# A change to a kernel

A Trainium2 kernel in raw Bass. Each change is traced through the code before it is run; then its result is given, and at the end why.

## The inputs

From the reference program:

~~~python
kernel_name = 'mk_audio_tower_d2_tok_aud1d256_r4_918fa2'
~~~

The reference program's inputs, by name, type and shape:

~~~text
x: float32 [128, 8192]
L0_tok_w1: float32 [16, 2, 3]
L0_tok_b1: float32 [16]
L0_tok_g1: float32 [16]
L0_tok_be1: float32 [16]
L0_tok_m1: float32 [16]
L0_tok_v1: float32 [16]
L0_tok_w2: float32 [64, 16, 3]
L0_tok_b2: float32 [64]
L0_tok_g2: float32 [64]
L0_tok_be2: float32 [64]
L0_tok_m2: float32 [64]
L0_tok_v2: float32 [64]
L0_tok_wq: float32 [8, 64]
L0_tok_bq: float32 [8]
L0_tok_wk: float32 [8, 64]
L0_tok_bk: float32 [8]
L0_tok_wv: float32 [64, 64]
L0_tok_bv: float32 [64]
L0_tok_gamma: float32 []
L0_tok_w3: float32 [128, 64, 4]
L0_tok_b3: float32 [128]
L0_tok_g3: float32 [128]
L0_tok_be3: float32 [128]
L0_tok_m3: float32 [128]
L0_tok_v3: float32 [128]
L0_attn_wqv_w: float32 [1536, 64]
L0_attn_wqv_b: float32 [1536]
L0_attn_wk: float32 [8, 64]
L0_attn_fanin_w: float32 [64, 64]
L0_attn_fanin_b: float32 [64]
L0_ffn_route_id: int32 [64]
L0_ffn_Wi: float32 [128, 64]
L0_ffn_bi: float32 [128]
L0_ffn_Wr: float32 [2, 16, 128, 128]
L0_ffn_br: float32 [2, 16, 128]
L0_ffn_Ws: float32 [2, 1, 128, 128]
L0_ffn_bs: float32 [2, 1, 128]
L0_ffn_Wo: float32 [64, 128]
L0_ffn_bo: float32 [64]
L1_attn_Wq: float32 [64, 512]
L1_attn_bq: float32 [512]
L1_attn_Wk: float32 [64, 512]
L1_attn_bk: float32 [512]
L1_attn_Wv: float32 [64, 512]
L1_attn_bv: float32 [512]
L1_attn_Wu: float32 [512, 64]
L1_attn_bu: float32 [64]
L1_ffn_router_w: float32 [8, 64]
L1_ffn_w1: float32 [8, 64, 64]
L1_ffn_b1: float32 [8, 64]
L1_ffn_w2: float32 [8, 64, 64]
L1_ffn_b2: float32 [8, 64]
~~~

## The kernel

This version passes the check below. Parts that the changes do not touch are left out, as marked.

~~~python
from collections import namedtuple
from contextlib import ExitStack
import concourse.bass as bass
from concourse import mybir
F32 = mybir.dt.float32
I32 = mybir.dt.int32
ALU = mybir.AluOpType
ACT = mybir.ActivationFunctionType
AX = mybir.AxisListType
P = 128
SAMPLES = 128
PAIRS = SAMPLES // 2
TOK = 128
D = 64
HEADS = 8
HID = 128
LAYERS = 2
ROUTES = 16
EXPERTS = 8
GROUP = 8
GROUPS = SAMPLES // GROUP
GP = GROUP // 2
# ... lines 23 to 30 left out
class Part:
    def __init__(self, nc, ctx, name):
        self.nc, self.ctx, self.name, self.mine = nc, ctx, name, []
    def sb(self, name, shape, dt=F32):
        return self.ctx.enter_context(self.nc.sbuf_tensor(f"{self.name}_{name}", shape, dt))
    def sem(self, name):
        s = self.ctx.enter_context(self.nc.semaphore(f"{self.name}_{name}"))
        self.mine.append(s)
        return s
    def sems(self, names):
        return named(**{n: self.sem(n) for n in names.split()})
# ... lines 42 to 47 left out
def spread(ap, axis, size):
    a = ap.unsqueeze(axis)
    shape = list(a.shape)
    shape[axis] = size
    return a.broadcast_to(shape)
def layer_norm_start(dve, nc, n, src, b, s):
    nc.vector.tensor_reduce(b.sum[:], src, AX.X, ALU.add).then_inc(s.ln_sum, 1)
    dve.wait_ge(s.ln_sum, n + 1)
    nc.vector.scalar_tensor_tensor(out=b.xc[:], in0=spread(b.sum[:], 2, D), scalar=-1.0 / D, in1=src,
                                   op0=ALU.mult, op1=ALU.add).then_inc(s.ln_centred, 1)
    dve.wait_ge(s.ln_centred, n + 1)
    nc.vector.tensor_tensor(b.sq[:], b.xc[:], b.xc[:], ALU.mult).then_inc(s.ln_squared, 1)
    dve.wait_ge(s.ln_squared, n + 1)
    nc.vector.tensor_reduce(b.var[:], b.sq[:], AX.X, ALU.add).then_inc(s.ln_sumsq, 1)
    dve.wait_ge(s.ln_sumsq, n + 1)
    nc.vector.tensor_scalar(b.var[:], b.var[:], 1.0 / D, EPS, ALU.mult, ALU.add).then_inc(s.ln_var, 1)
def layer_norm_end(dve, nc, n, b, s):
    dve.wait_ge(s.ln_root, n + 1)
    nc.vector.tensor_tensor(b.xn[:], b.xc[:], spread(b.rstd[:], 2, D), ALU.mult).then_inc(s.ln_done, 1)
def layer_norm_root(pool, nc, n, b, s):
    pool.wait_ge(s.ln_var, n + 1)
    nc.gpsimd.tensor_tensor(b.rstd[:], b.var[:], b.minus_half[:], ALU.pow).then_inc(s.ln_root, 1)
LN_SEMS = "ln_sum ln_centred ln_squared ln_sumsq ln_var ln_root ln_done half_set "
def layer_norm_buffers(part, ns):
    return named(sum=part.sb("ln_sum", [P, ns]), var=part.sb("ln_var", [P, ns]),
                           rstd=part.sb("ln_rstd", [P, ns]), minus_half=part.sb("ln_minus_half", [P, ns]),
                           xc=part.sb("ln_xc", [P, ns, D]), sq=part.sb("ln_sq", [P, ns, D]),
                           xn=part.sb("ln_xn", [P, ns, D]))
def tokenise(nc, A, h, PS):
    with ExitStack() as ctx:
# ... lines 78 to 83 left out
        wv = p.sb("wv", [P, P])
        bqk = p.sb("bqk", [40, 2])
        bv = p.sb("bv", [P, P])
        gamma = p.sb("gamma", [P, 1])
        ident = p.sb("ident", [P, P])
        cols = p.sb("cols", [P, 5, 3])
# ... lines 90 to 94 left out
        warm = p.sb("warm", [P, 1])
# ... lines 96 to 105 left out
        nmax = p.sb("nmax", [P, 2 * GP])
# ... lines 107 to 121 left out
        with nc.Block() as block:
            @block.sync
            def _(sp):
# ... lines 125 to 127 left out
                with sp.Fori(0, TURNS) as i:
                    for j in range(2):
                        n = 2 * i + j
                        sp.wait_ge(x_used[j], i)
                        rows = A.x_rows[bass.ds(n * 16, 16), :]
# ... lines 133 to 202 left out
            def _(act):
# ... lines 204 to 206 left out
                with act.Fori(0, TURNS) as i:
                    for j in range(2):
# ... lines 209 to 219 left out
                        nc.scalar.activation(q[:].rearrange("p a b -> p (a b)"), PS[0:40, 4, :], ACT.Identity,
                                             bias=bqk[:, 0:1]).then_inc(s.q, 1)
# ... lines 222 to 310 left out
    return bass.AP(tensor=a.tensor, offset=a.offset, ap=[[pstep, pn], [TOK + 2, HH], [ROWS, KEYS], [1, 2]])
def l1_attention(nc, A, h, PS):
    with ExitStack() as ctx:
        p = Part(nc, ctx, "l1")
        wq = p.sb("wq", [P, HEADS, P])
        wv = p.sb("wv", [P, 2 * HEADS * D])
        bv = p.sb("bv", [P, 2 * HEADS * D])
        fan = p.sb("fan", [P, P])
        fan_b = p.sb("fan_b", [P, P])
        ident = p.sb("ident", [P, P])
# ... lines 321 to 328 left out
        warm = p.sb("warm", [P, 1])
        ln = layer_norm_buffers(p, 2)
        xT = p.sb("xT", [P, 2, TOK])
        nxT = p.sb("nxT", [P, 2, TOK])
        xpad = p.sb("xpad", [P, 2, 2, TOK])
# ... lines 334 to 353 left out
        o_psum = [p.sem(f"o_psum{m}") for m in range(2)]
# ... lines 355 to 363 left out
        def run(eng, steps):
            steps(None, (0, 0, 0), (1, 1, 0))
            with eng.Fori(0, PAIRS // 2 - 1) as i:
                steps((2 * i, 0, i), (2 * i + 1, 1, i), (2 * i + 2, 0, i + 1))
                steps((2 * i + 1, 1, i), (2 * i + 2, 0, i + 1), (2 * i + 3, 1, i + 1))
            k = PAIRS // 2 - 1
            steps((2 * k, 0, k), (2 * k + 1, 1, k), None)
            steps((2 * k + 1, 1, k), None, None)
        with nc.Block() as block:
# ... lines 373 to 386 left out
            def _(dve):
                dve.wait_ge(s.weights, 16 * len(loads))
                dve.wait_ge(s.zeroed, 3)
                step = 0
# ... lines 391 to 414 left out
                for b in range(2):
                    rows = slice(64 * b, 64 * b + 64)
# ... lines 417 to 423 left out
                def normalise_1(n):
                    hp = h[:, bass.ds(n * 2, 2), :]
                    layer_norm_start(dve, nc, n, hp, ln, s)
                def normalise_2(n):
# ... lines 428 to 430 left out
                    hp = h[:, bass.ds(n * 2, 2), :]
# ... lines 432 to 483 left out
                def add_up(n):
# ... lines 485 to 487 left out
                    hp = h[:, bass.ds(n * 2, 2), :]
                    nc.vector.tensor_tensor(hp, hp, z[:].rearrange("p (b w) -> p b w", b=2), ALU.add)\
                        .then_inc(s.added, 1)
                def step(at, prev, this, nxt):
                    g, m = at // QUADS, at % QUADS
                    if prev and at == 1:
                        take_logits(*prev, KGROUPS - 2)
                    if prev and at == 5:
                        take_logits(*prev, KGROUPS - 1)
                    if this and at >= 9 and m == 1:
                        take_logits(*this, g - 2)
                    if this and at == 1:
                        take_xterm(this[0], this[1])
                    if this and at == 3:
                        take_v(this[0], this[1], 0)
                    if this and at == 6:
                        take_v(this[0], this[1], 1)
                    if nxt and at == 4:
                        normalise_1(nxt[0])
                    if nxt and at == 8:
                        normalise_2(nxt[0])
                    if prev and at == 11:
                        take_eT(prev[0], 0)
                    if prev and at == 16:
                        take_eT(prev[0], 1)
                    if prev and at == 22:
                        gate(*prev)
                    if prev and at == 25:
                        add_up(prev[0])
                    if nxt and at == 27:
                        take_x(nxt[0], nxt[1])
                    if nxt and at == 29:
                        take_q(nxt[0], nxt[1])
                    if this:
                        n, j, _ = this
                        mine = [c for c in range(4) if 4 * m + c in VECTOR_TILES]
                        dve.wait_ge(used[m], n * KGROUPS + g)
                        for c in mine:
                            key = g * KEYS + 4 * c + m
                            nc.vector.tensor_scalar(tiles[:, 4 * m + c, :], qs[:, j, :], xT[:, j, key:key + 1], 0.0,
                                                    ALU.subtract, ALU.max).then_inc(s.tile_vector, 1)
# ... lines 529 to 536 left out
            def _(act):
# ... lines 538 to 558 left out
                def step(at, prev, this, nxt):
                    g, m = at // QUADS, at % QUADS
                    if prev and at in (0, 4, 8):
                        exponentials(*prev, KGROUPS - 3 + g)
                    if this and at >= 12 and m == 0:
                        exponentials(*this, g - 3)
                    if prev and at in (14, 19):
                        take_a(prev[0], prev[1], (at - 14) // 5)
                    if prev and at == 21:
                        gate_exp(*prev)
                    if nxt and at == 31:
                        take_qterm(nxt[0], nxt[1])
                    if this:
                        n, j, _ = this
                        if at == 0:
                            act.wait_ge(s.x, n + 1)
                            act.wait_ge(s.q, n + 1)
                        mine = [c for c in range(4) if 4 * m + c in SCALAR_TILES]
                        act.wait_ge(used[m], n * KGROUPS + g)
                        for c in mine:
                            key = g * KEYS + 4 * c + m
                            nc.scalar.activation(tiles[:, 4 * m + c, :], qs[:, j, :], ACT.Relu,
                                                 bias=nxT[:, j, key:key + 1]).then_inc(s.tile_scalar, 1)
# ... lines 582 to 584 left out
            def _(pe):
# ... lines 586 to 662 left out
                def attend(n, j):
# ... lines 664 to 674 left out
                    mm.then_inc(o_psum[j], 1)
# ... lines 676 to 678 left out
                def step(at, prev, this, nxt):
                    g, m = at // QUADS, at % QUADS
                    if prev and at == 3:
                        transpose_logits(*prev, KGROUPS - 1)
                    if this and at >= 7 and m == 3:
                        transpose_logits(*this, g - 1)
                    if this and at == 1:
                        make_v(this[0], this[1], 1)
                    if prev and at in (6, 11):
                        transpose_e(prev[0], prev[1], (at - 6) // 5)
                    if prev and at in (9, 14):
                        transpose_back(prev[0], (at - 9) // 5)
                    if prev and at == 16:
                        attend(prev[0], prev[1])
                    if prev and at == 20:
                        fan_in(prev[0])
                    if nxt and at == 22:
                        if not prev:
                            pe.wait_ge(s.v, 2 * this[0] + 2)
                        make_x(nxt[0])
                    if nxt and at == 24:
                        if prev:
                            pe.wait_ge(s.z, prev[0] + 1)
                        make_q(nxt[0], nxt[1])
                    if nxt and at == 26:
                        make_qterm(nxt[0], nxt[1])
                    if nxt and at == 28:
                        make_xterm(nxt[0], nxt[1])
                    if nxt and at == 30:
                        make_v(nxt[0], nxt[1], 0)
                    if this:
                        quad(this[0], g, m)
# ... lines 711 to 717 left out
def routed_layers(nc, A, h, PS):
    with ExitStack() as ctx:
# ... lines 720 to 726 left out
        ident = p.sb("ident", [P, P])
# ... lines 728 to 732 left out
        warm = p.sb("warm", [P, 1])
        ln = layer_norm_buffers(p, GROUP)
        xT = p.sb("xT", [P, GP, TOK])
        hid = p.sb("hid", [P, LAYERS + 1, GP, 2, TOK])
        own = p.sb("own", [P, LAYERS, GP, HID + 1])
        res = p.sb("res", [P, GROUP, D])
        s = p.sems(LN_SEMS + "weights ids ones shared residual route_steps route warm xT_psum xT h0_psum "
                   "h0 own o_psum o added")
        hl_psum = [p.sem(f"layer_psum{m}") for m in range(LAYERS)]
        hl = [p.sem(f"layer{m}") for m in range(LAYERS)]
        loads = [(wi[:], A.rt_wi), (wr[:, :, 0:ROUTES, :], A.rt_wr), (ws[:], A.rt_ws), (wo[:], A.rt_wo),
                 (bi[:], A.rt_bi), (bo[:], A.rt_bo), (ident[:], A.ident), (ids[:], A.route_id)]
        with nc.Block() as block:
            @block.sync
            def _(sp):
                for dst, src in loads:
                    sp.dma_start(dst, src).then_inc(s.weights, 16)
            @block.gpsimd
            def _(pool):
                nc.gpsimd.memset(ln.minus_half[:], -0.5).then_inc(s.half_set, 1)
# ... lines 753 to 755 left out
                with pool.Fori(0, GROUPS) as n:
# ... lines 757 to 759 left out
                    for g in range(GP):
                        r = pool.value_load(route[0:1, bass.ds(n * GP + g, 1)], min_val=0, max_val=ROUTES)
                        last = nc.gpsimd.tensor_copy(own[:, :, g, :], wr[:, :, bass.ds(r, 1), :].rearrange(
                            "p l o c -> p (l o) c"))
                        last.then_inc(s.own, 1)
            @block.vector
            def _(dve):
                dve.wait_ge(s.weights, 16 * len(loads))
# ... lines 768 to 778 left out
                nc.vector.tensor_tensor(m1[:], m1[:], m2[:], ALU.mult).then_inc(s.route_steps, 1)
                nc.vector.tensor_scalar(idf[:], idf[:], -float(ROUTES), None, ALU.add).then_inc(s.route_steps, 1)
                dve.wait_ge(s.route_steps, 5)
                nc.vector.tensor_tensor(idf[:], idf[:], m1[:], ALU.mult).then_inc(s.route_steps, 1)
                dve.wait_ge(s.route_steps, 6)
                nc.vector.tensor_scalar(route[:], idf[:], float(ROUTES), None, ALU.add).then_inc(s.route, 1)
                with dve.Fori(0, GROUPS) as n:
                    hg = h[:, bass.ds(n * GROUP, GROUP), :]
                    layer_norm_start(dve, nc, n, hg, ln, s)
                    layer_norm_end(dve, nc, n, ln, s)
                    dve.wait_ge(s.xT_psum, n + 1)
                    nc.vector.tensor_copy(xT[:].rearrange("p a b -> p (a b)"), PS[:, 0, :]).then_inc(s.xT, 1)
                    dve.wait_ge(s.o_psum, n + 1)
                    nc.vector.tensor_tensor(res[:], PS[:, 7, :].rearrange("p (a b) -> p a b", a=GROUP),
                                            spread(bo[:], 1, GROUP), ALU.add).then_inc(s.o, 1)
                    dve.wait_ge(s.o, n + 1)
                    nc.vector.tensor_tensor(hg, hg, res[:], ALU.add).then_inc(s.added, 1)
            @block.scalar
            def _(act):
                act.wait_ge(s.weights, 16 * len(loads))
                nc.scalar.activation(warm[:], bi[:], ACT.Relu).then_inc(s.warm, 1)
                with act.Fori(0, GROUPS) as n:
                    act.wait_ge(s.h0_psum, n + 1)
                    for b in range(2):
                        nc.scalar.activation(hid[:, 0, :, b, :], PS[:, 1 + b, :].rearrange("p (g t) -> p g t", g=GP),
                                             ACT.Relu, bias=bi[:]).then_inc(s.h0, 1)
                    for l in range(LAYERS):
                        for g in range(GP):
                            act.wait_ge(hl_psum[l], GP * n + g // 2 * 2 + 2)
                            nc.scalar.activation(hid[:, l + 1, g], PS[:, 3 + 2 * l + g // 2, (g % 2) * 256:(g % 2) * 256 + 256]
                                                 .rearrange("p (b t) -> p b t", b=2), ACT.Relu,
                                                 bias=own[:, l, g, HID:HID + 1]).then_inc(hl[l], 1)
            @block.tensor
            def _(pe):
                pe.wait_ge(s.weights, 16 * len(loads))
                with pe.Fori(0, GROUPS) as n:
                    pe.wait_ge(s.ln_done, n + 1)
                    for g in range(GP):
                        mm = nc.tensor.transpose(PS[:, 0, g * P:(g + 1) * P],
                                                 ln.xn[:, 2 * g:2 * g + 2, :].rearrange("p b w -> p (b w)"), ident[:])
                    mm.then_inc(s.xT_psum, 1)
                    pe.wait_ge(s.xT, n + 1)
                    for b in range(2):
                        mm = nc.tensor.matmul(PS[:, 1 + b, :], wi[64 * b:64 * b + 64, :],
                                              xT[64 * b:64 * b + 64].rearrange("p a b -> p (a b)"), start=True, stop=True)
                    mm.then_inc(s.h0_psum, 1)
                    pe.wait_ge(s.own, GP * n + GP)
                    for l in range(LAYERS):
                        for g in range(GP):
                            if l == 0:
                                pe.wait_ge(s.h0, 2 * n + 2)
                            else:
                                pe.wait_ge(hl[l - 1], GP * n + g + 1)
                            nc.tensor.matmul(PS[:, 3 + 2 * l + g // 2, (g % 2) * 256:(g % 2) * 256 + 256],
                                             own[:, l, g, 0:HID], hid[:, l, g].rearrange("p b t -> p (b t)"),
                                             start=True, stop=True).then_inc(hl_psum[l], 1)
                    for g in range(GP):
                        pe.wait_ge(hl[LAYERS - 1], GP * n + g + 1)
                        for b in range(2):
                            mm = nc.tensor.matmul(PS[:, 7, (2 * g + b) * D:(2 * g + b + 1) * D], hid[:, LAYERS, g, b, :],
                                                  wo[:], start=True, stop=True)
# ... lines 840 to 878 stand in the diff
                for dst, src in loads:
                    sp.dma_start(dst, src).then_inc(s.weights, 16)
# ... lines 881 to 1026 stand in the diff
        p = Part(nc, ctx, "ex")
        EP = EXPERTS // 2
        rw = p.sb("rw", [P, EXPERTS])
        w1 = p.sb("w1", [P, EP, P])
        w2 = p.sb("w2", [P, EP, D])
        b1 = p.sb("b1", [P, EP])
        b2 = p.sb("b2", [1, 2, 2 * EP * D])
        ones = p.sb("ones", [1, P])
        ident = p.sb("ident", [P, P])
        earlier = p.sb("earlier", [P, EXPERTS, EXPERTS])
        warm = p.sb("warm", [P, 1])
        ln = layer_norm_buffers(p, GROUP)
        xall = p.sb("xall", [P, SAMPLES, D])
        weight = p.sb("weight", [P, SAMPLES, EXPERTS])
        xT = p.sb("xT", [P, GP, TOK])
        prob = p.sb("prob", [P, GP, 2, EXPERTS])
        stat = p.sb("stat", [P, GROUP])
        above = p.sb("above", [P, GROUP, EXPERTS, EXPERTS])
# ... lines 1045 to 1048 left out
        hid = p.sb("hid", [P, 2, EP, GP * TOK])
        part = p.sb("part", [P, 2, EXPERTS, D])
        acc = p.sb("acc", [P, GROUP, D])
        res = p.sb("res", [P, GROUP, D])
        s = p.sems(LN_SEMS + "weights warm x_kept xT_psum xT logit_psum r0 r1 r2 r3 r_exp r4 r5 r6 above tie rank0 rank "
                   "sel r7 r8 r9 weight x_copied wg xT2_psum xT2 y_psum scaled part_sum res out")
        hid_psum = [p.sem(f"hid_psum{m}") for m in range(4)]
        hid_done = [p.sem(f"hid{m}") for m in range(4)]
        loads = [(rw[:], A.ex_rw), (w1[:], A.ex_w1), (w2[:], A.ex_w2), (b1[:], A.ex_b1), (b2[:], A.ex_b2),
                 (ones[:], A.ones), (ident[:], A.ident), (earlier[:], A.earlier)]
        with nc.Block() as block:
            @block.sync
            def _(sp):
                for dst, src in loads:
                    sp.dma_start(dst, src).then_inc(s.weights, 16)
            @block.gpsimd
            def _(pool):
                nc.gpsimd.memset(ln.minus_half[:], -0.5).then_inc(s.half_set, 1)
# ... lines 1067 to 1070 left out
            def _(dve):
                dve.wait_ge(s.weights, 16 * len(loads))
                with dve.Fori(0, GROUPS) as n:
                    hg = h[:, bass.ds(n * GROUP, GROUP), :]
                    layer_norm_start(dve, nc, n, hg, ln, s)
                    layer_norm_end(dve, nc, n, ln, s)
                    dve.wait_ge(s.ln_done, n + 1)
                    nc.vector.tensor_copy(xall[:, bass.ds(n * GROUP, GROUP), :], ln.xn[:])
                    nc.vector.tensor_tensor(hg, hg, ln.xn[:], ALU.add).then_inc(s.x_kept, 1)
                    dve.wait_ge(s.xT_psum, n + 1)
                    nc.vector.tensor_copy(xT[:].rearrange("p a b -> p (a b)"), PS[:, 0, :]).then_inc(s.xT, 1)
# ... lines 1082 to 1087 left out
                    nc.vector.tensor_reduce(stat[:], pv, AX.X, ALU.max, negate=True).then_inc(s.r1, 1)
                    dve.wait_ge(s.r1, n + 1)
                    nc.vector.tensor_tensor(pv, pv, spread(stat[:], 2, EXPERTS), ALU.add).then_inc(s.r2, 1)
                    dve.wait_ge(s.r_exp, n + 1)
                    nc.vector.tensor_reduce(stat[:], pv, AX.X, ALU.add).then_inc(s.r3, 1)
                    dve.wait_ge(s.r3, n + 1)
                    nc.vector.reciprocal(stat[:], stat[:]).then_inc(s.r4, 1)
                    dve.wait_ge(s.r4, n + 1)
                    nc.vector.tensor_tensor(pv, pv, spread(stat[:], 2, EXPERTS), ALU.mult).then_inc(s.r5, 1)
                    dve.wait_ge(s.r5, n + 1)
                    own, other = spread(pv, 3, EXPERTS), spread(pv, 2, EXPERTS)
                    nc.vector.tensor_tensor(above[:], other, own, ALU.is_gt).then_inc(s.above, 1)
                    nc.vector.tensor_tensor(tie[:], other, own, ALU.is_equal).then_inc(s.tie, 1)
# ... lines 1101 to 1103 left out
                    nc.vector.tensor_tensor(tv, tv, spread(ev, 1, GROUP), ALU.mult).then_inc(s.rank0, 1)
# ... lines 1105 to 1108 left out
                    nc.vector.tensor_reduce(rank[:], tie[:], AX.X, ALU.add).then_inc(s.rank, 1)
                    dve.wait_ge(s.rank, n + 1)
                    nc.vector.scalar_tensor_tensor(out=rank[:], in0=rank[:], scalar=2.0, in1=pv, op0=ALU.is_lt,
                                                   op1=ALU.mult).then_inc(s.sel, 1)
                    dve.wait_ge(s.sel, n + 1)
                    nc.vector.tensor_reduce(stat[:], rank[:], AX.X, ALU.add).then_inc(s.r7, 1)
# ... lines 1115 to 1117 left out
                    nc.vector.reciprocal(stat[:], stat[:]).then_inc(s.r9, 1)
                    dve.wait_ge(s.r9, n + 1)
                    nc.vector.tensor_tensor(weight[:, bass.ds(n * GROUP, GROUP), :], rank[:],
                                            spread(stat[:], 2, EXPERTS), ALU.mult).then_inc(s.weight, 1)
            @block.scalar
            def _(act):
                act.wait_ge(s.weights, 16 * len(loads))
                nc.scalar.activation(warm[:], b1[:, 0:1], ACT.Exp).then_inc(s.warm, 1)
                with act.Fori(0, GROUPS) as n:
                    act.wait_ge(s.r2, n + 1)
                    nc.scalar.activation(prob[:], prob[:], ACT.Exp).then_inc(s.r_exp, 1)
            @block.tensor
            def _(pe):
                pe.wait_ge(s.weights, 16 * len(loads))
                with pe.Fori(0, GROUPS) as n:
                    pe.wait_ge(s.ln_done, n + 1)
# ... lines 1134 to 1136 left out
                    mm.then_inc(s.xT_psum, 1)
                    pe.wait_ge(s.xT, n + 1)
                    for g in range(GP):
                        for b in range(2):
                            rows = slice(64 * b, 64 * b + 64)
# ... lines 1142 to 1145 left out
        with nc.Block() as block:
            @block.sync
            def _(sp):
                with sp.Fori(0, GROUPS) as n:
                    sp.wait_ge(s.res, n + 1)
                    sp.dma_start(out_v[:, bass.ds(n * GROUP, GROUP), :], res[:]).then_inc(s.out, 16)
                sp.wait_ge(s.out, 16 * GROUPS)
            @block.gpsimd
            def _(pool):
                with pool.Fori(0, GROUPS) as n:
                    pool.wait_ge(s.xT2_psum, n)
                    nc.gpsimd.tensor_copy(xs[:], xall[:, bass.ds(n * GROUP, GROUP), :]).then_inc(s.x_copied, 1)
                    pool.wait_ge(s.scaled, 2 * GP * n)
                    nc.gpsimd.tensor_copy(wg[:], weight[:, bass.ds(n * GROUP, GROUP), :]).then_inc(s.wg, 1)
            @block.vector
            def _(dve):
                with dve.Fori(0, GROUPS) as n:
                    dve.wait_ge(s.xT2_psum, n + 1)
                    nc.vector.tensor_copy(xT[:].rearrange("p a b -> p (a b)"), PS[:, 0, :]).then_inc(s.xT2, 1)
                    dve.wait_ge(s.wg, n + 1)
                    for g in range(GP):
                        for a in range(2):
# ... lines 1168 to 1172 left out
                            nc.vector.tensor_tensor(part[:, :, a * EP:(a + 1) * EP, :],
                                                    PS[:, 5 + a, :].rearrange("p (b e d) -> p b e d", b=2, d=D),
                                                    spread(w, 3, D), ALU.mult).then_inc(s.scaled, 1)
                        dve.wait_ge(s.scaled, 2 * (n * GP + g) + 2)
                        nc.vector.tensor_reduce(acc[:, 2 * g:2 * g + 2, :], part[:].rearrange("p b e d -> p b d e"),
                                                AX.X, ALU.add).then_inc(s.part_sum, 1)
                    dve.wait_ge(s.part_sum, (n + 1) * GP)
                    dve.wait_ge(s.out, 16 * n)
                    nc.vector.tensor_tensor(res[:], h[:, bass.ds(n * GROUP, GROUP), :], acc[:], ALU.add)\
                        .then_inc(s.res, 1)
            @block.scalar
            def _(act):
                nc.scalar.activation(warm[:], b1[:, 0:1], ACT.Gelu).then_inc(s.warm, 1)
# ... lines 1186 to 1193 left out
            def _(pe):
                with pe.Fori(0, GROUPS) as n:
# ... lines 1196 to 1209 left out
                    for g in range(GP):
# ... lines 1211 to 1213 left out
                        for b in range(2):
                            for e in range(EP):
                                for a in range(2):
                                    rows = slice(64 * a, 64 * a + 64)
# ... lines 1218 to 1229 left out
def _columns(np, *vectors):
    return np.stack([np.tile(v, P // v.shape[0]) for v in vectors], axis=1)
def _layouts(np, I):
# ... lines 1233 to 1256 left out
    bqk = np.zeros((40, 2), f)
# ... lines 1258 to 1264 left out
    wqv = I["L0_attn_wqv_w"]
    q = wqv[0:HEADS * D].reshape(HEADS, D, D).transpose(2, 0, 1)
    wq = np.zeros((2, D, HEADS, 2, D), f)
    fan = np.zeros((2, D, 2, D), f)
    for b in range(2):
        wq[b, :, :, b, :] = q
        fan[b, :, b, :] = I["L0_attn_fanin_w"].T
    out["l1_wq"] = wq.reshape(P, HEADS, P)
    out["l1_wv"] = np.tile(wqv[HEADS * D:].T, (2, 1))
    out["l1_bv"] = np.broadcast_to(I["L0_attn_wqv_b"][HEADS * D:], (P, 2 * HEADS * D))
    out["l1_bq"] = np.tile(I["L0_attn_wqv_b"][0:HEADS * D].reshape(HEADS, D).T, (2, 1))
    out["wk_rows"] = np.broadcast_to(I["L0_attn_wk"].reshape(HEADS * D), (P, HEADS * D))
    out["wk_cols"] = np.tile(I["L0_attn_wk"].T, (2, 1))
    out["fan_w"] = fan.reshape(P, P)
    out["fan_b"] = np.broadcast_to(np.tile(I["L0_attn_fanin_b"], 2), (P, P))
    out["own_key"] = (np.arange(P)[:, None] // ROWS == np.arange(KEYS)[None, :]).astype(f)
    out["rt_wi"] = np.tile(I["L0_ffn_Wi"].T, (2, 1))
    out["rt_bi"] = I["L0_ffn_bi"][:, None]
    out["rt_wr"] = np.concatenate([I["L0_ffn_Wr"].transpose(3, 0, 1, 2), I["L0_ffn_br"].transpose(2, 0, 1)[..., None]], axis=3)
    out["rt_ws"] = np.concatenate([I["L0_ffn_Ws"][:, 0].transpose(2, 0, 1), I["L0_ffn_bs"][:, 0].T[..., None]], axis=2)
    out["rt_wo"] = I["L0_ffn_Wo"].T
    out["rt_bo"] = np.broadcast_to(I["L0_ffn_bo"], (P, D))
    out["route_id"] = I["L0_ffn_route_id"].reshape(1, PAIRS)
    out["ca_wqk"] = np.tile(np.stack([I["L1_attn_Wq"], I["L1_attn_Wk"]], axis=1), (2, 1, 1))
    out["ca_wv"] = np.tile(I["L1_attn_Wv"], (2, 1))
# ... lines 1290 to 1296 stand in the diff
    out["ex_rw"] = np.tile(I["L1_ffn_router_w"].T, (2, 1))
    out["ex_w1"] = np.tile(w1.transpose(2, 0, 1, 3).reshape(D, EXPERTS // 2, P), (2, 1, 1))
    out["ex_w2"] = I["L1_ffn_w2"].reshape(EXPERTS // 2, P, D).transpose(1, 0, 2)
    out["ex_b1"] = I["L1_ffn_b1"].reshape(EXPERTS // 2, P).T
    b2 = I["L1_ffn_b2"].reshape(EXPERTS // 2, 2, D).transpose(1, 0, 2).reshape(1, 2, 1, EXPERTS // 2 * D)
    out["ex_b2"] = np.broadcast_to(b2, (1, 2, 2, EXPERTS // 2 * D)).reshape(1, 2, EXPERTS * D)
    out["ones"] = np.ones((1, P), f)
    out["earlier"] = np.broadcast_to(np.tril(np.ones((EXPERTS, EXPERTS), f), -1), (P, EXPERTS, EXPERTS))
    return {n: np.ascontiguousarray(a) for n, a in out.items()}
def kernel(**inputs):
    import numpy as _np
    import concourse.bacc as _bacc
    from concourse import mybir as _mybir
    from concourse.bass_utils import run_bass_kernel_spmd as _run
    nc = _bacc.Bacc("TRN2", target_bir_lowering=False, num_devices=1)
    laid = _layouts(_np, {n: _np.asarray(a) for n, a in inputs.items()})
    arrays, aps = {}, {}
# ... lines 1314 to 1316 left out
    aps["out"] = nc.dram_tensor("out_dram", (SAMPLES, TOK, D), _mybir.dt.float32, kind="ExternalOutput").ap()
# ... lines 1318 to 1320 left out
~~~

## The check

Each version is built for the chip and then run in the instruction-level simulator with its race detector on. The run must end, and the outputs must be finite and agree with the reference within bounds. A version can fail by a data race, a semaphore race, a deadlock, NaN or inf, wrong values, a read of memory that it has not written, or a refusal by the build. The simulator fills memory that was never written with NaN and refuses most reads of bytes that still belong to an earlier tile. The race detector takes semaphore waits and drains, with what follows from them, as order. Queue order serves between TensorE's matmuls and transposes, except in the row-tile case below; on another engine it does not order a compute instruction's write after an earlier compute instruction's read, whatever the distance. It also counts as data races, when nothing orders them, two engines on one PSUM bank and 32-partition quadrant, reads included; two matmuls from different row tiles of one tiling mode into one bank and quadrant; and two Pool instructions in which different Q7 cores both read or both write the same 16 partitions, the cores being counted from each operand's start partition. A wait on an engine's compute instruction covers its earlier compute instructions. Most reads of SBUF or PSUM bytes last written under another tensor's name are refused, padding included.

## Change 1, to the kernel above

~~~diff
--- before.py
+++ after.py
@@ -840,39 +840,55 @@
                     mm.then_inc(s.o_psum, 1)
         p.end()
 MASKED = -1e30
+CG = 4
+CGROUPS = SAMPLES // CG
+HPAIRS = HEADS // 2
+def count(value):
+    return max(value, 0) if isinstance(value, int) else value
 def causal_attention(nc, A, h, PS):
     with ExitStack() as ctx:
         p = Part(nc, ctx, "ca")
-        HPAIRS = HEADS // 2
         wqk = p.sb("wqk", [P, 2, HEADS * D])
         wv = p.sb("wv", [P, HEADS * D])
         wu = p.sb("wu", [P, HPAIRS, D])
         bqk = p.sb("bqk", [P, 2, HPAIRS])
         bv = p.sb("bv", [P, HEADS * D])
-        bu = p.sb("bu", [P, D])
+        bu = p.sb("bu", [P, 1])
         ident = p.sb("ident", [P, P])
         mask = p.sb("mask", [P, TOK])
         later = p.sb("later", [P, 1])
         warm = p.sb("warm", [P, 1])
-        ln = layer_norm_buffers(p, GROUP)
-        xT = p.sb("xT", [P, GP, TOK])
-        qk = p.sb("qk", [P, 2, HPAIRS, 2, GP * TOK])
-        v = p.sb("v", [P, GROUP, HEADS * D])
+        ln = layer_norm_buffers(p, CG)
+        xpad = p.sb("xpad", [P, 2, CG // 2, 2, TOK])
+        q = p.sb("q", [P, 2, HPAIRS, CG, TOK])
+        kpad = p.sb("kpad", [P, 2, HPAIRS, CG, 2, TOK])
+        v = p.sb("v", [P, 2, CG, HEADS * D])
         sc = p.sb("sc", [P, 2, HEADS, TOK])
-        nmax = p.sb("nmax", [P, HEADS])
+        nmax = p.sb("nmax", [P, 2, HEADS])
         pr = p.sb("pr", [P, 2, HEADS, TOK])
-        tot = p.sb("tot", [P, HEADS])
-        prT = p.sb("prT", [P, 2, HEADS, TOK])
-        out = p.sb("out", [P, 2, HEADS * D])
-        outT = p.sb("outT", [P, 2, HPAIRS, TOK])
-        res = p.sb("res", [P, GROUP, D])
-        s = p.sems(LN_SEMS + "weights warm xT_psum xT q k v scores masked nmax shifted exp tot recip rinv "
-                   "prT_psum prT o_psum out outT_psum outT u_psum u added")
-        proj = [p.sem(f"proj{m}") for m in range(4)]
-        proj_used = [p.sem(f"proj_used{m}") for m in range(4)]
-        NPROJ = 2 * HPAIRS * 2 + GROUP
+        tot = p.sb("tot", [P, 2, HEADS])
+        prT = p.sb("prT", [P, HEADS, TOK])
+        outT = p.sb("outT", [P, HPAIRS, CG, TOK])
+        uT = p.sb("uT", [P, CG, TOK])
+        s = p.sems(LN_SEMS + "weights warm zeroed x_psum xpad q_psum q k_psum k_low k_high v_psum v scores masked nmax "
+                   "exp recip rinv norm prT_psum prT o_psum outT uT_psum uT u_psum half_added added")
         loads = [(wqk[:], A.ca_wqk), (wv[:], A.ca_wv), (wu[:], A.ca_wu), (bqk[:], A.ca_bqk), (bv[:], A.ca_bv),
                  (bu[:], A.ca_bu), (ident[:], A.ident), (mask[:], A.mask), (later[:], A.later)]
+        SKEW = 3
+        def run(eng, step):
+            def group(n, slot):
+                for b in range(CG):
+                    step(n, slot, b)
+            for n in range(-SKEW, 2):
+                group(n, n % 2)
+            middle = (CGROUPS - SKEW) // 2
+            with eng.Fori(1, middle) as i:
+                group(2 * i, 0)
+                group(2 * i + 1, 1)
+            for n in range(2 * middle, CGROUPS + 1):
+                group(n, n % 2)
+        def there(first, b=0):
+            return not isinstance(first, int) or 0 <= first + b < SAMPLES
         with nc.Block() as block:
             @block.sync
             def _(sp):
@@ -881,146 +897,183 @@
             @block.gpsimd
             def _(pool):
                 nc.gpsimd.memset(ln.minus_half[:], -0.5).then_inc(s.half_set, 1)
+                nc.gpsimd.memset(xpad[:], 0.0).then_inc(s.zeroed, 1)
+                nc.gpsimd.memset(kpad[:], 0.0).then_inc(s.zeroed, 1)
                 pool.wait_ge(s.half_set, 1)
-                with pool.Fori(0, GROUPS) as n:
-                    layer_norm_root(pool, nc, n, ln, s)
+                with pool.Fori(0, CGROUPS) as g:
+                    layer_norm_root(pool, nc, g, ln, s)
             @block.vector
             def _(dve):
                 dve.wait_ge(s.weights, 16 * len(loads))
-                with dve.Fori(0, GROUPS) as n:
-                    hg = h[:, bass.ds(n * GROUP, GROUP), :]
-                    layer_norm_start(dve, nc, n, hg, ln, s)
-                    layer_norm_end(dve, nc, n, ln, s)
-                    dve.wait_ge(s.xT_psum, n + 1)
-                    nc.vector.tensor_copy(xT[:].rearrange("p a b -> p (a b)"), PS[:, 4, :]).then_inc(s.xT, 1)
-                    for c in range(2 * HPAIRS, NPROJ):
-                        r = c % 4
-                        dve.wait_ge(proj[r], n * (NPROJ // 4) + c // 4 + 1)
-                        if c < 4 * HPAIRS:
-                            hp, b = (c - 2 * HPAIRS) // 2, c % 2
-                            nc.vector.tensor_scalar(qk[:, 1, hp, b, :], PS[:, r, :], bqk[:, 1, hp:hp + 1], None, ALU.add)\
-                                .then_inc(proj_used[r], 1)
-                        else:
-                            nc.vector.tensor_tensor(v[:, c - 4 * HPAIRS, :], PS[:, r, :], bv[:], ALU.add)\
-                                .then_inc(proj_used[r], 1)
-                    def softmax_in(b):
-                        m = n * GROUP + b
-                        dve.wait_ge(s.scores, m + 1)
+                dve.wait_ge(s.zeroed, 2)
+                def step(n, slot, b):
+                    t = CG * n + b
+                    if there(t):
+                        dve.wait_ge(s.exp, t + 1)
+                        nc.vector.reciprocal(tot[:, b % 2], tot[:, b % 2]).then_inc(s.recip, 1)
+                    if there(t + 3):
+                        vslot = slot if b == 0 else 1 - slot
+                        dve.wait_ge(s.v_psum, t + 4)
+                        dve.wait_ge(s.o_psum, count(t - 4))
+                        nc.vector.tensor_tensor(v[:, vslot, (b + 3) % CG, :], PS[:, 0, :], bv[:], ALU.add)\
+                            .then_inc(s.v, 1)
+                    if there(t):
+                        dve.wait_ge(s.recip, t + 1)
+                        nc.vector.tensor_scalar(tot[:, b % 2], tot[:, b % 2], later[:], None, ALU.mult).then_inc(s.rinv, 1)
+                        dve.wait_ge(s.rinv, t + 1)
+                        nc.vector.tensor_tensor(pr[:, b % 2], pr[:, b % 2], spread(tot[:, b % 2], 2, TOK), ALU.mult)\
+                            .then_inc(s.norm, 1)
+                    if there(t + 2):
+                        dve.wait_ge(s.scores, t + 3)
                         nc.vector.scalar_tensor_tensor(
-                            out=sc[:, b % 2], in0=PS[:, 2 * (b % 2):2 * (b % 2) + 2, :].rearrange("p a (h t) -> p (a h) t", t=TOK),
+                            out=sc[:, b % 2], in0=PS[:, 2:4, :].rearrange("p a (h t) -> p (a h) t", t=TOK),
                             scalar=D ** -0.5, in1=spread(mask[:], 1, HEADS), op0=ALU.mult, op1=ALU.add)\
                             .then_inc(s.masked, 1)
-                        dve.wait_ge(s.masked, m + 1)
-                        nc.vector.tensor_reduce(nmax[:], sc[:, b % 2], AX.X, ALU.max, negate=True).then_inc(s.nmax, 1)
-                        dve.wait_ge(s.nmax, m + 1)
-                        nc.vector.tensor_tensor(sc[:, b % 2], sc[:, b % 2], spread(nmax[:], 2, TOK), ALU.add)\
-                            .then_inc(s.shifted, 1)
-                    softmax_in(0)
-                    for b in range(GROUP):
-                        m = n * GROUP + b
-                        if b + 1 < GROUP:
-                            softmax_in(b + 1)
-                        dve.wait_ge(s.exp, m + 1)
-                        nc.vector.tensor_reduce(tot[:], pr[:, b % 2], AX.X, ALU.add).then_inc(s.tot, 1)
-                        dve.wait_ge(s.tot, m + 1)
-                        nc.vector.reciprocal(tot[:], tot[:]).then_inc(s.recip, 1)
-                        dve.wait_ge(s.recip, m + 1)
-                        nc.vector.tensor_scalar(tot[:], tot[:], later[:], None, ALU.mult).then_inc(s.rinv, 1)
-                        dve.wait_ge(s.rinv, m + 1)
-                        dve.wait_ge(s.o_psum, m + 1)
-                        nc.vector.tensor_tensor(
-                            out[:, b % 2].rearrange("p (h a w) -> p h a w", a=2, w=D),
-                            PS[:, 6, :].rearrange("p (h a w) -> p h a w", a=2, w=D),
-                            spread(tot[:].rearrange("p (a h) -> p h a", a=2), 3, D), ALU.mult).then_inc(s.out, 1)
-                        dve.wait_ge(s.u_psum, m + 1)
-                        nc.vector.tensor_tensor(res[:, b, :], PS[:, 7, 0:D], bu[:], ALU.add).then_inc(s.u, 1)
-                    dve.wait_ge(s.u, n * GROUP + GROUP)
-                    nc.vector.tensor_tensor(hg, hg, res[:], ALU.add).then_inc(s.added, 1)
+                        dve.wait_ge(s.masked, t + 3)
+                        nc.vector.tensor_reduce(nmax[:, b % 2], sc[:, b % 2], AX.X, ALU.max, negate=True)\
+                            .then_inc(s.nmax, 1)
+                    if there(CG * (n + 2)) and b == 0:
+                        dve.wait_ge(s.x_psum, n + 3)
+                        xv = PS[:, 7, 0:CG // 2 * TOK].rearrange("p (a t) -> p a t", t=TOK)
+                        dve.wait_ge(s.v_psum, count(CG * (n + 1)))
+                        nc.vector.tensor_copy(xpad[0:64, slot, :, 0, :], xv[0:64])
+                        nc.vector.tensor_copy(xpad[64:128, slot, :, 1, :], xv[64:128]).then_inc(s.xpad, 1)
+                    if there(t + 6):
+                        kslot = 1 - slot if b < 2 else slot
+                        hp = (b + 2) % CG
+                        dve.wait_ge(s.k_psum, t + 7)
+                        dve.wait_ge(s.scores, count(CG * n + (0 if b < 2 else CG)))
+                        nc.vector.tensor_scalar(kpad[0:64, kslot, hp, :, 0, :],
+                                                PS[0:64, 1, :].rearrange("p (a t) -> p a t", t=TOK),
+                                                bqk[0:64, 1, hp:hp + 1], None, ALU.add).then_inc(s.k_low, 1)
+                    if there(CG * (n - 1)) and b == 1:
+                        dve.wait_ge(s.u_psum, n)
+                        uv = PS[:, 7, :].rearrange("p (a c w) -> p a c w", a=CG, c=2)
+                        hg = h[:, bass.ds(CG * (n - 1), CG), :]
+                        nc.vector.tensor_tensor(hg, hg, uv[:, :, 0, :], ALU.add).then_inc(s.half_added, 1)
+                        dve.wait_ge(s.half_added, n)
+                        nc.vector.tensor_tensor(hg, hg, uv[:, :, 1, :], ALU.add).then_inc(s.added, 1)
+                    if there(CG * (n + 3)) and b == 2:
+                        layer_norm_start(dve, nc, n + 3, h[:, bass.ds(CG * (n + 3), CG), :], ln, s)
+                    if there(CG * (n + 3)) and b == 3:
+                        dve.wait_ge(s.x_psum, n + 3)
+                        layer_norm_end(dve, nc, n + 3, ln, s)
+                run(dve, step)
             @block.scalar
             def _(act):
                 act.wait_ge(s.weights, 16 * len(loads))
+                act.wait_ge(s.zeroed, 2)
                 nc.scalar.activation(warm[:], later[:], ACT.Exp).then_inc(s.warm, 1)
-                with act.Fori(0, GROUPS) as n:
-                    for c in range(2 * HPAIRS):
-                        r, hp, b = c % 4, c // 2, c % 2
-                        act.wait_ge(proj[r], n * (NPROJ // 4) + c // 4 + 1)
-                        nc.scalar.activation(qk[:, 0, hp, b, :], PS[:, r, :], ACT.Identity, bias=bqk[:, 0, hp:hp + 1])\
-                            .then_inc(proj_used[r], 1)
-                    for b in range(GROUP):
-                        m = n * GROUP + b
-                        act.wait_ge(s.shifted, m + 1)
-                        nc.scalar.activation(pr[:, b % 2], sc[:, b % 2], ACT.Exp).then_inc(s.exp, 1)
-                        act.wait_ge(s.prT_psum, m + 1)
-                        nc.scalar.activation(prT[:, b % 2], PS[:, 4:6, :].rearrange("p a (h t) -> p (a h) t", t=TOK),
+                def step(n, slot, b):
+                    t = CG * n + b
+                    if there(t - 1):
+                        act.wait_ge(s.o_psum, t)
+                        nc.scalar.activation(outT[:, :, (b - 1) % CG, :], PS[:, 6, :].rearrange("p (a t) -> p a t", t=TOK),
+                                             ACT.Copy).then_inc(s.outT, 1)
+                    if there(t + 1):
+                        e = (b + 1) % 2
+                        act.wait_ge(s.nmax, t + 2)
+                        act.wait_ge(s.prT_psum, count(t))
+                        for c in range(HEADS):
+                            last = nc.scalar.activation(pr[:, e, c, :], sc[:, e, c, :], ACT.Exp, bias=nmax[:, e, c:c + 1],
+                                                        accum_out=tot[:, e, c:c + 1])
+                        last.then_inc(s.exp, 1)
+                    if there(t):
+                        act.wait_ge(s.prT_psum, t + 1)
+                        nc.scalar.activation(prT[:], PS[:, 4:6, :].rearrange("p a (h t) -> p (a h) t", t=TOK),
                                              ACT.Copy).then_inc(s.prT, 1)
-                        act.wait_ge(s.outT_psum, m + 1)
-                        nc.scalar.activation(outT[:, b % 2].rearrange("p a b -> p (a b)"), PS[:, 7, :], ACT.Copy)\
-                            .then_inc(s.outT, 1)
+                    if there(t + 6):
+                        kslot = 1 - slot if b < 2 else slot
+                        hp = (b + 2) % CG
+                        act.wait_ge(s.scores, count(CG * n + (0 if b < 2 else CG)))
+                        act.wait_ge(s.q_psum, t + 7)
+                        nc.scalar.activation(q[:, kslot, hp].rearrange("p a t -> p (a t)"), PS[:, 0, :], ACT.Identity,
+                                             bias=bqk[:, 0, hp:hp + 1]).then_inc(s.q, 1)
+                        act.wait_ge(s.k_psum, t + 7)
+                        act.wait_ge(s.k_low, t + 7)
+                        nc.scalar.activation(kpad[64:128, kslot, hp, :, 1, :],
+                                             PS[64:128, 1, :].rearrange("p (a t) -> p a t", t=TOK), ACT.Identity,
+                                             bias=bqk[64:128, 1, hp:hp + 1]).then_inc(s.k_high, 1)
+                    if there(CG * (n - 1)) and b == 0:
+                        act.wait_ge(s.uT_psum, n)
+                        nc.scalar.activation(uT[:].rearrange("p a t -> p (a t)"), PS[:, 7, :], ACT.Identity, bias=bu[:])\
+                            .then_inc(s.uT, 1)
+                run(act, step)
             @block.tensor
             def _(pe):
                 pe.wait_ge(s.weights, 16 * len(loads))
-                with pe.Fori(0, GROUPS) as n:
-                    pe.wait_ge(s.ln_done, n + 1)
-                    for g in range(GP):
-                        mm = nc.tensor.transpose(PS[:, 4, g * P:(g + 1) * P],
-                                                 ln.xn[:, 2 * g:2 * g + 2, :].rearrange("p b w -> p (b w)"), ident[:])
-                    mm.then_inc(s.xT_psum, 1)
-                    pe.wait_ge(s.xT, n + 1)
-                    pe.wait_ge(s.masked, n * GROUP)
-                    for c in range(NPROJ):
-                        r, b = c % 4, c % 2
-                        pe.wait_ge(proj_used[r], n * (NPROJ // 4) + c // 4)
-                        rows = slice(64 * b, 64 * b + 64)
-                        if c < 4 * HPAIRS:
-                            i, hp = c // (2 * HPAIRS), (c // 2) % HPAIRS
-                            mm = nc.tensor.matmul(PS[:, r, :], wqk[rows, i, hp * P:(hp + 1) * P],
-                                                  xT[rows].rearrange("p a b -> p (a b)"), start=True, stop=True)
-                        else:
-                            mm = nc.tensor.matmul(PS[:, r, :], xT[rows, (c - 4 * HPAIRS) // 2, :], wv[rows, :],
+                def step(n, slot, b):
+                    t = CG * n + b
+                    other = 1 - slot
+                    if there(t + 2):
+                        kslot, kb = (slot, b + 2) if b < 2 else (other, b - 2)
+                        made = CG * n + CG if b < 2 else CG * n + 2 * CG
+                        pe.wait_ge(s.q, made)
+                        pe.wait_ge(s.k_high, made)
+                        pe.wait_ge(s.masked, t + 2)
+                        for hp in range(HPAIRS):
+                            mm = nc.tensor.matmul(PS[:, 2 + hp // 2, (hp % 2) * 2 * TOK:(hp % 2 + 1) * 2 * TOK],
+                                                  q[:, kslot, hp, kb, :],
+                                                  kpad[:, kslot, hp, kb].rearrange("p a t -> p (a t)"),
                                                   start=True, stop=True)
-                        mm.then_inc(proj[r], 1)
-                    for r in range(4):
-                        pe.wait_ge(proj_used[r], (n + 1) * (NPROJ // 4))
-                    def scores(b):
-                        if b >= 2:
-                            pe.wait_ge(s.masked, n * GROUP + b - 1)
-                        for hp in range(HPAIRS):
-                            for a in range(2):
-                                rows = slice(64 * a, 64 * a + 64)
-                                cols = slice((b // 2) * TOK, (b // 2 + 1) * TOK)
-                                mm = nc.tensor.matmul(PS[:, 2 * (b % 2) + a, hp * TOK:(hp + 1) * TOK],
-                                                      qk[rows, 0, hp, b % 2, cols], qk[rows, 1, hp, b % 2, cols],
-                                                      start=True, stop=True)
                         mm.then_inc(s.scores, 1)
-                    scores(0)
-                    for b in range(GROUP):
-                        m = n * GROUP + b
-                        if b + 1 < GROUP:
-                            scores(b + 1)
-                        pe.wait_ge(s.exp, m + 1)
-                        pe.wait_ge(s.prT, m)
+                    if there(t):
+                        pe.wait_ge(s.norm, t + 1)
+                        pe.wait_ge(s.prT, t)
                         for c in range(HEADS):
                             mm = nc.tensor.transpose(PS[:, 4 + c // 4, (c % 4) * TOK:(c % 4 + 1) * TOK], pr[:, b % 2, c, :],
                                                      ident[:])
                         mm.then_inc(s.prT_psum, 1)
-                        pe.wait_ge(s.prT, m + 1)
-                        pe.wait_ge(s.out, m)
+                    if there(CG * (n - 1)) and b == 0:
+                        pe.wait_ge(s.outT, CG * n)
+                        if there(CG * (n + 2)):
+                            pe.wait_ge(s.xpad, n + 3)
+                        for hp in range(HPAIRS):
+                            a = hp % 2
+                            mm = nc.tensor.matmul(PS[64 * a:64 * a + 64, 7, :], wu[:, hp, :],
+                                                  outT[:, hp].rearrange("p a t -> p (a t)"), start=(hp < 2), stop=(hp >= 2))
+                        mm.then_inc(s.uT_psum, 1)
+                    if there(t + 6):
+                        xslot = other if b < 2 else slot
+                        hp = (b + 2) % CG
+                        xv = xpad[:, xslot].rearrange("p a c t -> p (a c t)")
+                        if b == 2:
+                            pe.wait_ge(s.xpad, n + 3)
+                        pe.wait_ge(s.v, count(t + 4))
+                        nc.tensor.matmul(PS[:, 0, :], wqk[:, 0, hp * P:(hp + 1) * P], xv, start=True, stop=True)\
+                            .then_inc(s.q_psum, 1)
+                        pe.wait_ge(s.k_high, t + 6)
+                        nc.tensor.matmul(PS[:, 1, :], wqk[:, 1, hp * P:(hp + 1) * P], xv, start=True, stop=True)\
+                            .then_inc(s.k_psum, 1)
+                    if there(CG * (n - 1)) and b == 1:
+                        pe.wait_ge(s.uT, n)
+                        for m in range(CG):
+                            mm = nc.tensor.transpose(PS[:, 7, m * TOK:(m + 1) * TOK], uT[:, m, :], ident[:])
+                        mm.then_inc(s.u_psum, 1)
+                    if there(t + 4):
+                        if there(t + 6):
+                            pe.wait_ge(s.q, t + 7)
+                        else:
+                            pe.wait_ge(s.v, t + 4)
+                        nc.tensor.matmul(PS[:, 0, :], xpad[:, other, b // 2, b % 2, :], wv[:], start=True, stop=True)\
+                            .then_inc(s.v_psum, 1)
+                    if there(t):
+                        pe.wait_ge(s.prT, t + 1)
+                        pe.wait_ge(s.v, t + 1)
+                        pe.wait_ge(s.outT, t)
                         for c in range(HEADS):
-                            head = 2 * (c % HPAIRS) + c // HPAIRS
-                            mm = nc.tensor.matmul(PS[:, 6, head * D:(head + 1) * D], prT[:, b % 2, c, :],
-                                                  v[:, b, head * D:(head + 1) * D], start=True, stop=True)
+                            hp, a = c // 2, c % 2
+                            mm = nc.tensor.matmul(PS[64 * a:64 * a + 64, 6, hp * TOK:(hp + 1) * TOK],
+                                                  v[:, slot, b, c * D:(c + 1) * D], prT[:, c, :], start=True, stop=True)
                         mm.then_inc(s.o_psum, 1)
-                        pe.wait_ge(s.out, m + 1)
-                        pe.wait_ge(s.u, m)
-                        for hp in range(HPAIRS):
-                            mm = nc.tensor.transpose(PS[:, 7, hp * TOK:(hp + 1) * TOK], out[:, b % 2, hp * P:(hp + 1) * P],
-                                                     ident[:])
-                        mm.then_inc(s.outT_psum, 1)
-                        pe.wait_ge(s.outT, m + 1)
-                        for hp in range(HPAIRS):
-                            mm = nc.tensor.matmul(PS[:, 7, 0:D], outT[:, b % 2, hp, :], wu[:, hp, :],
-                                                  start=(hp == 0), stop=(hp == HPAIRS - 1))
-                        mm.then_inc(s.u_psum, 1)
+                    if there(CG * (n + 3)) and b == 3:
+                        pe.wait_ge(s.ln_done, n + 4)
+                        pe.wait_ge(s.added, count(n))
+                        for m in range(CG // 2):
+                            mm = nc.tensor.transpose(PS[:, 7, m * P:(m + 1) * P],
+                                                     ln.xn[:, 2 * m:2 * m + 2, :].rearrange("p b w -> p (b w)"), ident[:])
+                        mm.then_inc(s.x_psum, 1)
+                run(pe, step)
         p.end()
 def experts(nc, A, h, PS):
     with ExitStack() as ctx:
@@ -1290,7 +1343,7 @@
     out["ca_wu"] = I["L1_attn_Wu"].reshape(HEADS // 2, P, D).transpose(1, 0, 2)
     out["ca_bqk"] = np.stack([I["L1_attn_bq"], I["L1_attn_bk"]]).reshape(2, HEADS // 2, P).transpose(2, 0, 1)
     out["ca_bv"] = np.broadcast_to(I["L1_attn_bv"], (P, HEADS * D))
-    out["ca_bu"] = np.broadcast_to(I["L1_attn_bu"], (P, D))
+    out["ca_bu"] = np.concatenate([I["L1_attn_bu"], np.zeros(D, f)])[:, None]
     out["mask"] = np.triu(np.full((P, TOK), MASKED, f))
     out["later"] = (np.arange(P) > 0).astype(f)[:, None]
     w1 = I["L1_ffn_w1"].reshape(EXPERTS // 2, 2, D, D)
~~~

### Trace

1. The hunks, in order.
   - Constants: `CG = 4`, `CGROUPS = 32`, `HPAIRS`, `count` are added.
   - Buffers: `bu` becomes [P,1]. `xpad`, `q`, `kpad`, two-slot `v`, two-slot `nmax`/`tot`, `outT` and `uT` replace the old set. The `proj`/`proj_used` semaphores go, and new ones come.
   - `run`/`there`: n runs -3..1 unrolled, 2..27 in a loop, 28..32 unrolled. `there` masks indices outside 0..127 when n is an int.
   - Pool: memsets of `xpad` and `kpad`, and a layer-norm loop over 32 groups.
   - DVE, ACT, PE: one software-pipelined `step` each. Banks: 0 for q and v, 1 for k, 2-3 scores, 4-5 transposed probabilities, 6 for o, 7 for x, uT and u.
   - Host: `ca_bu` becomes a column whose second half is zero.

2. Loop cover. `middle = (32-3)//2 = 14`, so `Fori(1, 14)` gives n = 2..27, and the tail starts at 28. At n = 27 the largest indices are t+6 = 117 and group n+3 = 30, so the unmasked branches are all valid there. Slots alternate with n % 2, and -3 % 2 = 1 fits. This closes.

3. Space. `kpad` is 2·4·4·2·128·4 = 32 KiB, and `q` and `v` are 16 KiB each. `sc`, `pr` and `outT` are 8 KiB each. With `h` at 32 KiB the sum stays near 150 KiB, far from 208.

4. Layout of the products. Does a 128-row contraction with `xpad` mix two samples? `xpad[0:64, slot, :, 0, :]` and `xpad[64:128, slot, :, 1, :]` are the only rows written after the zeroing, so the tiled weights meet one sample each. `kpad` holds head a=0 in rows 0:64 of its c=0 half and a=1 in the other, so score column index is 2·hp+a. The o product writes head c = 2·hp+a to rows 64a, which matches `wu` reshaped to (hp, 128, D). The uT halves hold hp 0,2 and hp 1,3. Both are added to `hg`, and the bias sits only in the first half. Values close.

5. Accumulation in bank 7. `start=(hp < 2)` clears quadrants 0-1 for hp 0 and quadrants 2-3 for hp 1. hp 2 and hp 3 then add. The Trainium skill's PSUM page puts the zero region at the bank times the quadrants written, so the groups do not clear each other.

6. Zeroing. DVE and ACT both run `wait_ge(s.zeroed, 2)`. PE reaches the buffers through `s.xpad` and `s.k_high`, and ACT waits `s.k_low` before posting `k_high`. The zero halves are therefore written and ordered before the first read.

7. Bank 7 sharing. At (n,3) x waits `added >= n`. At (n+1,0) uT waits `xpad >= n+4` in its own terms. Is uT at n = 30 ordered behind the DVE read at n = 29, when no x is made and the `xpad` wait is skipped? PE at (29,2) waits `norm >= 119`, which DVE posts after `added` of (29,1), and a wait covers earlier instructions. That closes, and n = 31, 32 are alike. In the prologue, x at (-2,3) is behind `pe.wait_ge(s.xpad, n + 3)` at (-2,2).

8. Deadlock. For a middle trip at t: PE scores t+2 need `masked >= t+2` (DVE, step before). DVE norm t needs `exp >= t+1` (ACT, step before). PE transposes need norm t. ACT copies prT. PE makes q and k t+6, ACT and DVE evacuate them, then PE makes v. At b = 0, uT needs outT = 4n, which ACT posts at the head of its step, and `xpad` n+3, which DVE posts after scores of the same PE step. At b = 1, u waits for ACT's uT from (n,0). No cycle appears. The first x needs only `ln_done >= 1`, which DVE posts at (-3,3).

9. Slot reuse. ACT's q for group n+2 at b >= 2 waits `scores >= 4n+4`, the end of group n in that slot. For b < 2 it waits 4n, the end of group n-1. `xpad` waits `v_psum >= 4(n+1)`, after group n's last reader. `v` waits `o_psum >= t-4` for sample t+3, whose slot predecessor is sample t-5, count t-4. `pr` and `tot` wait `prT_psum >= t` before t+1 overwrites t-1. These close.

10. Bank 1. PE writes k number t+6 behind `k_high >= t+6`, meaning all earlier k outputs were read, and `k_low` precedes `k_high`. This holds from the first trip: t = -6 waits 0, t = -5 waits 1.

11. Bank 0 in steady state. The q matmul waits `s.v, count(t + 4)`, so the v made one step earlier has been read. The v matmul waits `s.q >= t+7`, so the q of this step has been read. The chain q → v → q is closed only when a v matmul lies between two q matmuls.

12. Does a v matmul lie between the first q matmuls? q starts at t+6 >= 0, that is t = -6; v starts at t+4 >= 0, that is t = -4. So t = -6 and t = -5 have a q and no v. By hand on PE:
    - (-2,2), t = -6: `xpad >= 1`, `v >= 0`, then q0 into `PS[:, 0, :]`, `q_psum` = 1; `k_high >= 0`; k0 into bank 1.
    - The v block is masked (t+4 = -2), and so are o and scores.
    - (-2,3), t = -5: scores masked (t+2 = -3), transposes masked. The `xpad` wait applies only at b == 2. `pe.wait_ge(s.v, count(t + 4))` is `count(-1)` = 0 and passes. q1 then goes into `PS[:, 0, :]`.
    ACT reads q0 from `PS[:, 0, :]` after `q_psum >= 1`, and posts `s.q` = 1. PE has waited for neither `s.q >= 1` nor `k_high >= 1`. The `k_high >= 1` wait (t+6) comes only after q1 is issued.

13. Could anything else order ACT's read of q0 before q1? PE's latest prior wait is `xpad >= 1`, which DVE posts before q0 exists. No wait after q0 precedes q1 except the two at zero. ACT's read and PE's write are thus unordered on the same bytes, and they are also two engines on one bank and its quadrants.

14. The next pair. At t = -4, q2 waits `v >= count(0)` = 0. The `k_high >= 1` taken at t = -5 covers the read of q0, not of q1, and `ln_done >= 2` for x at (-2,3) follows DVE and Pool work, not ACT's read of q1. So q2 over q1 is unordered too. At t = -4 the v matmul waits `s.q >= 3`, and from t = -3 `v >= 1` holds the chain. At the end, v without q falls back to `s.v >= t+4`, which is right.

15. Weighing. Shapes, values, slots and liveness hold. The fault that remains is in the prologue: the second q projection overwrites bank 0 with no wait on ACT's evacuation of the first, on every schedule. A matmul of 512 columns follows only k0, so it would likely overlap the read in time as well. The race detector would be expected to report this first; wrong values in q0 would only be a consequence.

Verdict before the run: it fails with a data race (chance of passing: 4 in 100).

### Result

The version failed with a data race.

~~~text
PsumBankConflict: PSUM bank conflict (core 0): Activation READ(banks) and the earlier PE WRITE(banks) both use PSUM bank 0, partitions 0-31, and nothing orders them: the earlier instruction is PE instruction #27016 and engine Activation is only synchronized with PE instructions through #27014.
Prior Instruction I-6814 :  PE Matmult wait:S[ca_v]>=0 out=[dt.float32@banks_set:[[4096, 128], [1, 512]]] in=[dt.float32@ca_xpad_set:[[1024, 128], [1, 512]], dt.float32@ca_wqk_set+128:[[1024, 128], [1, 128]]] start_tensor_calc=True stop_tensor_calc=True tile_size=(128, 128) tile_position=(0, 0)  update:S[ca_q_psum]++1
Current Instruction I-6096 : ACT Activation wait:S[ca_q_psum]>=1 out=[dt.float32@ca_q_set:[[4096, 128], [1, 512]]] in=[dt.float32@banks_set:[[4096, 128], [1, 512]], dt.float32@ca_bqk_set:[[8, 128], [1, 1]], 1, 0] func=ActivationFunctionType.Identity  update:S[ca_q]++1
~~~

## Trying a fix

Steps 12 and 13 found this: I-6814, PE #27016, is the q1 matmul with `S[ca_v]>=0`; I-6096 is ACT's read of q0, synchronized only through #27014. Step 14 covers q2. A repair needs `s.q >= t + 6` before each q matmul, including trips without a v matmul.

~~~diff
--- before.py
+++ after.py
@@ -1041,4 +1041,5 @@
                             pe.wait_ge(s.xpad, n + 3)
                         pe.wait_ge(s.v, count(t + 4))
+                        pe.wait_ge(s.q, t + 6)
                         nc.tensor.matmul(PS[:, 0, :], wqk[:, 0, hp * P:(hp + 1) * P], xv, start=True, stop=True)\
                             .then_inc(s.q_psum, 1)
~~~

At t = -6, -5 and -4 the new wait asks 0, 1 and 2, so each earlier q has left bank 0. ACT posts that count one step earlier, needing only PE work already issued, so no cycle arises. From t = -3 the preceding v matmul already asked for it. Banks 1 to 7, slots and the tail were recounted without finding another gap; a hidden value or build fault is the remaining risk. Chance of passing: 87 in 100.

The patched version passed the check.

The run bears out the cause: with `pe.wait_ge(s.q, t + 6)` the whole check passes, though the patched version was not run on a chip. The patch cures the fault. The wait adds order only at t = -5 and t = -4, where no v matmul stands between two q matmuls. The forecast's "needing only PE work already issued" is false: at t = -4 ACT first needs DVE's `s.k_low`. DVE posts that after `k_psum >= 1`, from the k0 matmul that PE has already issued, so there is still no cycle.

## Why change 1 failed

The deciding rule is in the Trainium skill's PSUM page: two engines on one bank and quadrant need ordering. The old code gave it with `pe.wait_ge(proj_used[r], ...)`, which the change removed. A chip can be harmed too: where the two accesses overlap, that page gives `PSUM_COLLISION` and wrong read data, and here the write also falls on the bytes that ACT reads.

The trace in hindsight. The forecast was right, and by the real cause. Steps 12 and 13 decided it and hold: two q matmuls with no v matmul between them, and no other order. Step 14's second gap, at t = -4, was reported by no run of its own; in the patched version `s.q >= 2` closes it. The space and deadlock counts of steps 3 and 8 are borne out, as far as the simulator goes, by the patched version's pass. Step 15's overlap in time rested on an estimate that no run tested.

To carry over. When a software pipeline reuses one PSUM bank for two products and guards each through the other's semaphore, walk through the prologue and tail trips where only one product exists and check that some wait still puts the last reader before the next write.
